# A change to a kernel

A Trainium2 kernel in raw Bass. Each change is traced through the code before it is run; then its result is given, and at the end why.

## The reference

~~~python
import numpy as np
import jax
import jax.numpy as jnp
def _softmax(x, axis=-1):
    return jax.nn.softmax(x, axis=axis)
def _gelu(x):
    return jax.nn.gelu(x, approximate=True)
def _silu(x):
    return jax.nn.silu(x)
def _sigmoid(x):
    return jax.nn.sigmoid(x)
def _layernorm(x, axis=-1, eps=1e-05):
    m = jnp.mean(x, axis=axis, keepdims=True)
    v = jnp.var(x, axis=axis, keepdims=True)
    return (x - m) / jnp.sqrt(v + eps)
def _scatter_add(tgt, idx, src, axis=0):
    return tgt.at[idx].add(src)
def _segment_sum(src, seg, n):
    return jax.ops.segment_sum(src, seg, n)
kernel_name = 'mk_macaron_d1_jaxref_r4_4f53df'
def setup_inputs(seed: int=0):
    np.random.seed(seed)
    _w = jnp.asarray
    def _L0_attn_setup():
        import jax, jax.numpy as jnp
        import numpy as np
        B, S, D, H, R = (8, 256, 256, 8, 32)
        DH = D // H
        def _lowrank(xh, U, V, b):
            t = jnp.einsum('bshd,hrd->bshr', xh, V)
            return jnp.einsum('bshr,hdr->bshd', t, U) + b
        key = jax.random.key(seed)
        ks = jax.random.split(key, 10)
        p = lambda k, shape: jax.random.normal(k, shape, dtype=jnp.float32) * 0.02
        return {'x': jax.random.normal(ks[0], (B, S, D), dtype=jnp.float32), 'Uq': p(ks[1], (H, DH, R)), 'Vq': p(ks[2], (H, R, DH)), 'bq': p(ks[3], (H, DH)), 'Uk': p(ks[4], (H, DH, R)), 'Vk': p(ks[5], (H, R, DH)), 'bk': p(ks[6], (H, DH)), 'Uv': p(ks[7], (H, DH, R)), 'Vv': p(ks[8], (H, R, DH)), 'bv': p(ks[9], (H, DH))}
    _L0_attn_in = _L0_attn_setup()
    def _L0_ffn_setup():
        import math
        import jax, jax.numpy as jnp
        import numpy as np
        B, T, D = (4, 1024, 256)
        H = 16
        HD = D // H
        CAP = int(1024 * 0.125)
        DFF = int(D * 4 * 2 / 3)
        EPS = 1e-06
        def rmsnorm(x, g):
            return x * jax.lax.rsqrt(jnp.mean(x * x, axis=-1, keepdims=True) + EPS) * g
        key = jax.random.key(seed)
        ks = jax.random.split(key, 9)
        s = lambda k, shape: jax.random.normal(k, shape, jnp.float32) * 0.02
        return {'x': jax.random.normal(ks[0], (B, T, D), jnp.float32), 'w_router': s(ks[1], (D,)), 'W_qkv': s(ks[2], (3 * D, D)), 'W_out': s(ks[3], (D, D)), 'g1': jnp.ones((D,), jnp.float32), 'g2': jnp.ones((D,), jnp.float32), 'W1': s(ks[4], (DFF, D)), 'W2': s(ks[5], (DFF, D)), 'W3': s(ks[6], (D, DFF))}
    _L0_ffn_in = _L0_ffn_setup()
    _d = {'L0_attn_x': _L0_attn_in['x'], 'L0_attn_Uq': _L0_attn_in['Uq'], 'L0_attn_Vq': _L0_attn_in['Vq'], 'L0_attn_bq': _L0_attn_in['bq'], 'L0_attn_Uk': _L0_attn_in['Uk'], 'L0_attn_Vk': _L0_attn_in['Vk'], 'L0_attn_bk': _L0_attn_in['bk'], 'L0_attn_Uv': _L0_attn_in['Uv'], 'L0_attn_Vv': _L0_attn_in['Vv'], 'L0_attn_bv': _L0_attn_in['bv'], 'L0_ffn_w_router': _L0_ffn_in['w_router'], 'L0_ffn_W_qkv': _L0_ffn_in['W_qkv'], 'L0_ffn_W_out': _L0_ffn_in['W_out'], 'L0_ffn_g1': _L0_ffn_in['g1'], 'L0_ffn_g2': _L0_ffn_in['g2'], 'L0_ffn_W1': _L0_ffn_in['W1'], 'L0_ffn_W2': _L0_ffn_in['W2'], 'L0_ffn_W3': _L0_ffn_in['W3']}
    _x0 = _d['L0_attn_x']
    _d['L0_attn_x'] = jax.random.normal(jax.random.fold_in(jax.random.key(seed), 1), (8, 2048, 256), dtype=_x0.dtype)
    del _x0
    return _d
def reference(L0_attn_x, L0_attn_Uq, L0_attn_Vq, L0_attn_bq, L0_attn_Uk, L0_attn_Vk, L0_attn_bk, L0_attn_Uv, L0_attn_Vv, L0_attn_bv, L0_ffn_w_router, L0_ffn_W_qkv, L0_ffn_W_out, L0_ffn_g1, L0_ffn_g2, L0_ffn_W1, L0_ffn_W2, L0_ffn_W3):
    def _L0_attn_ref(x, Uq, Vq, bq, Uk, Vk, bk, Uv, Vv, bv):
        import jax, jax.numpy as jnp
        import numpy as np
        B, S, D, H, R = (8, 256, 256, 8, 32)
        DH = D // H
        def _lowrank(xh, U, V, b):
            t = jnp.einsum('bshd,hrd->bshr', xh, V)
            return jnp.einsum('bshr,hdr->bshd', t, U) + b
        b_, s_, _ = x.shape
        xh = x.reshape(b_, s_, H, DH)
        q = _lowrank(xh, Uq, Vq, bq)
        k = _lowrank(xh, Uk, Vk, bk)
        v = _lowrank(xh, Uv, Vv, bv)
        scores = jnp.einsum('bqhd,bkhd->bhqk', q, k) / DH ** 0.5
        attn = jax.nn.softmax(scores, axis=-1)
        out = jnp.einsum('bhqk,bkhd->bqhd', attn, v)
        return out.reshape(b_, s_, D)
    def _L0_ffn_ref(x, w_router, W_qkv, W_out, g1, g2, W1, W2, W3):
        import math
        import jax, jax.numpy as jnp
        import numpy as np
        B, T, D = (4, 1024, 256)
        H = 16
        HD = D // H
        CAP = int(1024 * 0.125)
        DFF = int(D * 4 * 2 / 3)
        EPS = 1e-06
        def rmsnorm(x, g):
            return x * jax.lax.rsqrt(jnp.mean(x * x, axis=-1, keepdims=True) + EPS) * g
        Bq, Tq, Dq = x.shape
        scores = x @ w_router
        _, idx = jax.lax.top_k(scores, CAP)
        x_sel = jnp.take_along_axis(x, idx[:, :, None], axis=1)
        h = rmsnorm(x_sel, g1)
        qkv = (h @ W_qkv.T).reshape(Bq, CAP, 3, H, HD)
        q, k, v = jnp.moveaxis(qkv, 2, 0)
        att = jnp.einsum('bqhd,bkhd->bhqk', q, k) / math.sqrt(HD)
        mask = jnp.triu(jnp.ones((CAP, CAP), bool), 1)
        att = jnp.where(mask, -jnp.inf, att)
        att = jax.nn.softmax(att, axis=-1)
        o = jnp.einsum('bhqk,bkhd->bqhd', att, v).reshape(Bq, CAP, Dq)
        x_attn = o @ W_out.T
        h2 = rmsnorm(x_sel + x_attn, g2)
        x_ff = jax.nn.silu(h2 @ W1.T) * (h2 @ W2.T) @ W3.T
        x_proc = x_sel + x_attn + x_ff
        out = x.at[jnp.arange(Bq)[:, None], idx].set(x_proc)
        return out
    x = L0_attn_x
    x = x + 0.5 * _L0_ffn_ref(_layernorm(x, axis=-1), L0_ffn_w_router, L0_ffn_W_qkv, L0_ffn_W_out, L0_ffn_g1, L0_ffn_g2, L0_ffn_W1, L0_ffn_W2, L0_ffn_W3)
    x = x + _L0_attn_ref(_layernorm(x, axis=-1), L0_attn_Uq, L0_attn_Vq, L0_attn_bq, L0_attn_Uk, L0_attn_Vk, L0_attn_bk, L0_attn_Uv, L0_attn_Vv, L0_attn_bv)
    x = x + 0.5 * _L0_ffn_ref(_layernorm(x, axis=-1), L0_ffn_w_router, L0_ffn_W_qkv, L0_ffn_W_out, L0_ffn_g1, L0_ffn_g2, L0_ffn_W1, L0_ffn_W2, L0_ffn_W3)
    return x
_drawn_inputs = setup_inputs
def setup_inputs(seed=0):
    import zlib
    import numpy as np
    out = dict(_drawn_inputs(seed))
    spreads = {'L0_ffn_g1': (1.0, 0.6), 'L0_ffn_g2': (1.0, 0.6)}
    factors = {'L0_attn_Uq': 8.0,
     'L0_attn_Vq': 8.0,
     'L0_attn_bq': 8.0,
     'L0_attn_Uk': 8.0,
     'L0_attn_Vk': 8.0,
     'L0_attn_Uv': 8.0,
     'L0_attn_Vv': 8.0,
     'L0_attn_bv': 4.111,
     'L0_ffn_w_router': 8.0,
     'L0_ffn_W_qkv': 8.0,
     'L0_ffn_W_out': 8.0,
     'L0_ffn_W1': 8.0,
     'L0_ffn_W2': 8.0,
     'L0_ffn_W3': 8.0}
    for name, (base, spread) in spreads.items():
        noise = np.random.default_rng([zlib.crc32(name.encode()), seed]).standard_normal(out[name].shape)
        drawn = base * np.exp(spread * noise) if base else spread * noise
        out[name] = jnp.asarray(drawn.astype(out[name].dtype))
    for name, factor in factors.items():
        out[name] = (out[name] * factor).astype(out[name].dtype)
    return out
~~~

## The kernel

This version passes the check below. Parts that the changes do not touch are left out, as marked.

~~~python
from contextlib import ExitStack, contextmanager
import concourse.bass as bass
from concourse import mybir
P = 128
F32 = mybir.dt.float32
F32R = mybir.dt.float32r
U32 = mybir.dt.uint32
I32 = mybir.dt.int32
ALU = mybir.AluOpType
ACT = mybir.ActivationFunctionType
AX = mybir.AxisListType
B, S, D = 8, 2048, 256
T = S // P
H, DH = 8, 32
HG = P // DH
NG = H // HG
CAP = 128
FH, FD = 16, 16
DFF = 682
DFF_HALF = DFF // 2
DFF_TILES = (DFF + P - 1) // P
LN_EPS = 1e-5
RMS_EPS = 1e-6
LOWEST = -3.0e38
class Chain:
    def __init__(self, engine, semaphore, base=0):
        self.engine, self.semaphore, self.base, self.n = engine, semaphore, base, 0
    def step(self, instruction):
        self.n += 1
        instruction.then_inc(self.semaphore, 1)
        self.engine.wait_ge(self.semaphore, self.base + self.n)
        return instruction
@contextmanager
def cleared_semaphores(nc):
    used = []
    yield used
    nc.clear_and_free_semaphores(used)
    nc.all_engine_barrier()
def score_pass(nc, tag, x, add, w_router, y, scores):
    adding = add is not None
    with ExitStack() as ctx:
        used = ctx.enter_context(cleared_semaphores(nc))
        def sb(name, shape, dt=F32):
            return ctx.enter_context(nc.sbuf_tensor(f"{tag}_{name}", shape, dt))
        def sem(name):
            handle = nc.alloc_semaphore(f"{tag}_{name}")
            used.append(handle)
            return handle
        xb = sb("x", [P, 2, T, D])
        ab = sb("add", [P, 2, T, D]) if adding else None
        yb = sb("y", [P, 2, T, D])
        w = sb("w", [P, D])
# ... lines 53 to 60 left out
        pt = ctx.enter_context(nc.psum_tensor(f"{tag}_pt", [P, P], F32))
# ... lines 62 to 82 left out
            def load(i, k):
                b = 2 * i + k
                src = x[bass.ds(b * S, S), :].rearrange("(t p) d -> p t d", p=P)
                sp.dma_start(xb[:, k], src).then_inc(x_in[k], 16)
                if adding:
                    src = add[bass.ds(b * S, S), :].rearrange("(t p) d -> p t d", p=P)
                    sp.dma_start(ab[:, k], src).then_inc(a_in[k], 16)
# ... lines 90 to 96 left out
        @block.gpsimd
        def _(pool):
            nc.gpsimd.memset(ones[:], 1.0).then_inc(id_ready, 1)
            pool.wait_ge(id_ready, 1)
            nc.gpsimd.affine_select(out=ident[:], in_=ones[:], compare_op=ALU.is_equal, fill=0.0, base=0,
                                    pattern=[[-1, P]], channel_multiplier=1).then_inc(id_ready, 1)
            if adding:
                with pool.Fori(0, B // 2) as i:
                    for k in range(2):
                        pool.wait_ge(x_in[k], i * 16 + 16)
                        pool.wait_ge(a_in[k], i * 16 + 16)
                        for q in range(4):
                            t4 = slice(4 * q, 4 * q + 4)
# ... lines 110 to 176 left out
        def _(pe):
            pe.wait_ge(id_ready, 2)
            pe.wait_ge(scores_done, B)
            nc.tensor.transpose(pt[:], sall[:].rearrange("p b t -> p (b t)"), ident[:]).then_inc(transposed, 1)
def pick_tokens(nc, tag, scores, picked):
    with ExitStack() as ctx:
        used = ctx.enter_context(cleared_semaphores(nc))
        def sb(name, shape, dt=F32):
            return ctx.enter_context(nc.sbuf_tensor(f"{tag}_{name}", shape, dt))
        def sem(name):
            handle = nc.alloc_semaphore(f"{tag}_{name}")
            used.append(handle)
            return handle
# ... lines 190 to 197 left out
        pt = ctx.enter_context(nc.psum_tensor(f"{tag}_pt", [P, B], F32))
# ... lines 199 to 206 left out
        def _(sp):
            sp.dma_start(sc[:], scores.rearrange("(b t) p -> b (t p)", b=B)).then_inc(loaded, 16)
        @block.gpsimd
        def _(pool):
            nc.gpsimd.memset(ones[:], 1.0).then_inc(consts, 1)
            nc.gpsimd.iota(first_row_i[:], pattern=[[S, B]], base=0, channel_multiplier=0).then_inc(consts, 1)
            pool.wait_ge(consts, 2)
            nc.gpsimd.affine_select(out=ident[:], in_=ones[:], compare_op=ALU.is_equal, fill=0.0, base=0,
                                    pattern=[[-1, B]], channel_multiplier=1).then_inc(consts, 1)
            nc.gpsimd.tensor_copy(first_row[:], first_row_i[:]).then_inc(consts, 1)
# ... lines 217 to 232 left out
        def _(pe):
            pe.wait_ge(consts, 4)
            pe.wait_ge(indices_done, 1)
            nc.tensor.transpose(pt[:], indexf[:], ident[:]).then_inc(transposed, 1)
def routed_ffn(nc, tag, x, add, picked, w_qkvT, w_outT, g1, g2, w1T, w2T, w3T, y):
    adding = add is not None
    NB = 4
    ROUNDS = B // NB
    NC = D // P
    PAIRS = P // (2 * FD)
    GH = P // FD
    with ExitStack() as ctx:
        used = ctx.enter_context(cleared_semaphores(nc))
        def sb(name, shape, dt=F32):
            return ctx.enter_context(nc.sbuf_tensor(f"{tag}_{name}", shape, dt))
        def sem(name):
            handle = nc.alloc_semaphore(f"{tag}_{name}")
            used.append(handle)
            return handle
# ... lines 252 to 264 left out
        xs = sb("xs", [P, NB, D])
        ads = sb("ads", [P, NB, D]) if adding else None
        chosen = sb("chosen", [P, NB], U32)
        stats = sb("stats", [P, NB, 6])
# ... lines 269 to 289 left out
        ps = ctx.enter_context(nc.psum_tensor(f"{tag}_ps", [P, 8, 512], F32))
# ... lines 291 to 340 left out
        BANK_H = 4
        BANK_K, BANK_Q = 4, 6
        BANK_V = 0
        BANK_S = 0
        BANK_PT = 4
        BANK_O = 6
        BANK_W = 0
        BANK_H2 = 2
        def bank_up(s):
            return 4 * ((s + 1) % 2)
        block = ctx.enter_context(nc.Block())
        @block.sync
        def _(sp):
            sp.dma_start(wqkv[:], w_qkvT.rearrange("(c p) n -> p c n", p=P)).then_inc(weights_in, 16)
            sp.dma_start(wout[:], w_outT.rearrange("(c p) n -> p c n", p=P)).then_inc(weights_in, 16)
            sp.dma_start(w1[:], w1T.rearrange("(c p) n -> p c n", p=P)).then_inc(weights_in, 16)
            sp.dma_start(w2[:], w2T.rearrange("(c p) n -> p c n", p=P)).then_inc(weights_in, 16)
            full = DFF // P
            sp.dma_start(w3[:, 0:full, :], w3T[0:full * P, :].rearrange("(c p) n -> p c n", p=P)
                         ).then_inc(weights_in, 16)
            sp.dma_start(w3[0:DFF - full * P, full, :], w3T[full * P:DFF, :]).then_inc(weights_in, 16)
            sp.dma_start(gain[:, 0, :], g1).then_inc(weights_in, 16)
            sp.dma_start(gain[:, 1, :], g2).then_inc(weights_in, 16)
        WEIGHTS = 8 * 16
        @block.gpsimd
        def _(pool):
            own = Chain(pool, consts)
            own.step(nc.gpsimd.memset(ones[:], 1.0))
            own.step(nc.gpsimd.memset(zeros[:], 0.0))
# ... lines 370 to 373 left out
            nc.gpsimd.affine_select(out=head_half[:], in_=ones[:, 0:GH], compare_op=ALU.is_ge, fill=0.0, base=0,
                                    pattern=[[-FD, GH]], channel_multiplier=1).then_inc(consts, 1)
            pool.wait_ge(consts, 5)
            nc.gpsimd.affine_select(out=head_of[:], in_=head_half[:], compare_op=ALU.is_ge, fill=0.0, base=FD - 1,
                                    pattern=[[FD, GH]], channel_multiplier=-1).then_inc(consts, 1)
            with pool.Fori(0, ROUNDS) as i:
                def at(s):
                    return i * NB + s + 1
                pool.wait_ge(row_done, i * NB)
                nc.gpsimd.tensor_copy(chosen[:], picked[:, bass.ds(i * NB, NB)]).then_inc(chosen_done, 1)
                pool.wait_ge(chosen_done, i + 1)
                pool.sem_inc(gather_turn, 1)
                for s in range(NB):
                    index = chosen[:, s:s + 1]
# ... lines 388 to 394 left out
                if adding:
                    for s in range(NB):
                        pool.wait_ge(x_in[s], i * 32 + 32)
                        nc.gpsimd.tensor_tensor(xs[:, s, :], xs[:, s, :], ads[:, s, :],
                                                ALU.add).then_inc(rows_ready, 1)
                def shift(s):
                    pool.wait_ge(max_done, at(s))
                    nc.gpsimd.tensor_tensor(att[:, s], att[:, s], rowmax[:, s].unsqueeze(2).to_broadcast([P, FH, P]),
                                            ALU.subtract).then_inc(shifted_done, 1)
                def normalize(s):
                    pool.wait_ge(recip_done, at(s))
                    nc.gpsimd.tensor_tensor(att[:, s], att[:, s], rowsum[:, s].unsqueeze(2).to_broadcast([P, FH, P]),
                                            ALU.mult).then_inc(probs_done, 1)
# ... lines 408 to 412 left out
                for s in range(NB):
                    pool.wait_ge(row_done, at(s))
                    pool.sem_inc(scatter_turn, 1)
                    index = chosen[:, s:s + 1]
                    nc.gpsimd.indirect_dma_start(
                        out=y, out_offset=bass.IndirectOffsetOnAxis(ap=index, axis=0), in_=row[:, s, :],
                        in_offset=None).then_inc(row_out, 16)
                    pool.wait_ge(row_out, at(s) * 16)
        @block.vector
        def _(dve):
# ... lines 423 to 427 left out
            with dve.Fori(0, ROUNDS) as i:
                own = Chain(dve, dve_own, i * ROUND_STEPS + 1)
                def at(s):
                    return i * NB + s + 1
                def c(n):
                    return sm[:, n, :]
                def newton(r, var, scratch, out, done):
                    own.step(nc.vector.tensor_tensor(c(scratch), c(r), c(r), ALU.mult))
                    own.step(nc.vector.tensor_tensor(c(scratch), c(scratch), c(var), ALU.mult))
                    own.step(nc.vector.tensor_scalar(c(scratch), c(scratch), -0.5, 1.5, ALU.mult, ALU.add))
                    nc.vector.tensor_tensor(c(out), c(r), c(scratch), ALU.mult).then_inc(done, 1)
                    dve.wait_ge(done, i + 1)
                for s in range(NB):
                    if adding:
                        dve.wait_ge(rows_ready, at(s))
                    else:
                        dve.wait_ge(x_in[s], i * 16 + 16)
                    last = nc.vector.bn_stats(stats[:, s, :], xs[:, s, :])
# ... lines 446 to 500 left out
                def gate(s):
                    u = bank_up(s)
                    dve.wait_ge(tanh_done, at(s))
                    own.step(nc.vector.scalar_tensor_tensor(
                        act1[:, s % 2].rearrange("p (n f) -> p n f", n=2), sig[:, s % 2].rearrange("p (n f) -> p n f", n=2),
                        1.0, ps[:, u:u + 2, 0:DFF_HALF], ALU.add, ALU.mult))
                    if s >= 2:
                        dve.wait_ge(gated_turned, at(s - 2))
                    nc.vector.scalar_tensor_tensor(
                        gated[:, s % 2].rearrange("p (n f) -> p n f", n=2), act1[:, s % 2].rearrange("p (n f) -> p n f", n=2),
                        0.5, ps[:, u + 2:u + 4, 0:DFF_HALF], ALU.mult, ALU.mult).then_inc(gated_done, 1)
                def final_row(s):
                    u = bank_up(s)
                    dve.wait_ge(down_done, at(s))
                    own.step(nc.vector.tensor_tensor(proc[:, s, :], ps[:, u + 2, 0:D], xr[:, s, :], ALU.add))
                    nc.vector.scalar_tensor_tensor(row[:, s, :], proc[:, s, :], 0.5, xs[:, s, :],
                                                   ALU.mult, ALU.add).then_inc(row_done, 1)
# ... lines 518 to 528 left out
                def at(s):
                    return i * NB + s + 1
# ... lines 531 to 572 left out
                def tanh(s):
                    act.wait_ge(up_done, at(s))
                    u = bank_up(s)
                    if s >= 2:
                        act.wait_ge(gated_done, at(s - 2))
                    nc.scalar.activation(sig[:, s % 2].rearrange("p (n f) -> p n f", n=2), ps[:, u:u + 2, 0:DFF_HALF],
                                         ACT.Tanh, scale=0.5).then_inc(tanh_done, 1)
                def copy_gatedT(s):
                    u = bank_up(s)
                    act.wait_ge(gated_turned, at(s))
                    if s >= 2:
                        act.wait_ge(down_done, at(s - 2))
                    nc.scalar.copy(gatedT[:, s % 2, 0:4, :].rearrange("p a t -> p (a t)"), ps[:, u, :])
                    nc.scalar.copy(gatedT[:, s % 2, 4, :], ps[:, u + 1, 0:P])
                    nc.scalar.copy(gatedT[0:DFF - 5 * P, s % 2, 5, :], ps[0:DFF - 5 * P, u + 1, P:2 * P]
                                   ).then_inc(gatedT_done, 1)
# ... lines 589 to 599 left out
                def at(s):
                    return i * NB + s + 1
# ... lines 602 to 668 left out
                def up(s):
                    u = bank_up(s)
                    if s >= 2:
                        pe.wait_ge(row_done, at(s - 2))
                    for w, bank in ((w1, u), (w2, u + 2)):
                        for n in range(2):
                            for c in range(NC):
                                last = nc.tensor.matmul(ps[:, bank + n, 0:DFF_HALF], hT[:, c, s, :],
                                                        w[:, c, n * DFF_HALF:(n + 1) * DFF_HALF], start=(c == 0),
                                                        stop=(c == NC - 1))
                    last.then_inc(up_done, 1)
# ... lines 680 to 699 left out
ROUND_STEPS = 48
def project(nc, tag, x, lowrank, biases, v_bias, qk, v_dram):
    with ExitStack() as ctx:
        used = ctx.enter_context(cleared_semaphores(nc))
        def sb(name, shape, dt=F32):
            return ctx.enter_context(nc.sbuf_tensor(f"{tag}_{name}", shape, dt))
        def sem(name):
            handle = nc.alloc_semaphore(f"{tag}_{name}")
            used.append(handle)
            return handle
        NQ = 4
        TQ = T // NQ
# ... lines 712 to 725 left out
        pT = ctx.enter_context(nc.psum_tensor(f"{tag}_pT", [P, NG, 512], F32))
        pqk = ctx.enter_context(nc.psum_tensor(f"{tag}_pqk", [P, 2 * NG, 512], F32))
        pv = ctx.enter_context(nc.psum_tensor(f"{tag}_pv", [P, 2, 512], F32))
# ... lines 729 to 750 left out
        FACTORS = 2 * 3 * H * 16 + 3 * 16
        OWN = 10
        block = ctx.enter_context(nc.Block())
        @block.gpsimd
        def _(pool):
            nc.gpsimd.memset(ones[:], 1.0).then_inc(consts, 1)
            pool.wait_ge(consts, 1)
            nc.gpsimd.affine_select(out=ident[:], in_=ones[:], compare_op=ALU.is_equal, fill=0.0, base=0,
                                    pattern=[[-1, P]], channel_multiplier=1).then_inc(consts, 1)
# ... lines 760 to 770 left out
            def load(i, k):
                src = x[bass.ds((i * 2 + k) * S, S), :].rearrange("(t p) d -> p t d", p=P)
                sp.dma_start(xb[:, k], src).then_inc(x_in[k], 16)
            def store(i, k, n):
                at = (i * 2 + k) * NQ + n + 1
                tok = slice(n * TQ * P, (n + 1) * TQ * P)
                dst = qk[bass.ds(i * 2 + k, 1)].rearrange("a part g c s -> part c (a g) s")
                sp.wait_ge(hi_done, at * 4)
                sp.dma_start(dst[0, :, :, tok], hi[:, n % 2].bitcast(F32)).then_inc(hi_out[n % 2], 16)
                sp.wait_ge(lo_done, at * 4)
                sp.dma_start(dst[1, :, :, tok], lo[:, n % 2].bitcast(F32)).then_inc(lo_out[n % 2], 16)
                sp.wait_ge(v_copied, at * 2)
                sp.dma_start(v_dram[bass.ds((i * 2 + k) * S + n * TQ * P, TQ * P), :]
                             .rearrange("(t p) d -> p t d", p=P), v[:, n % 2]).then_inc(v_out[n % 2], 16)
# ... lines 785 to 797 left out
        def _(dve):
# ... lines 799 to 803 left out
            with dve.Fori(0, B // 2) as i:
                for k in range(2):
# ... lines 806 to 828 left out
                    for n in range(NQ):
                        at = b * NQ + n
                        dve.wait_ge(hi_done, at * 4)
                        if n >= 2:
                            dve.wait_ge(lo_out[n % 2], (i * 2 + k) * 32 + (n // 2) * 16)
                            dve.wait_ge(v_out[n % 2], (i * 2 + k) * 32 + (n // 2) * 16)
                        else:
                            dve.wait_ge(lo_out[n % 2], (i * 2 + k) * 32)
                            dve.wait_ge(v_out[n % 2], (i * 2 + k) * 32)
# ... lines 838 to 857 left out
                    def normal(n):
                        for t in range(n * TQ, (n + 1) * TQ):
                            nc.scalar.activation(xb[:, k, t, :], xb[:, k, t, :], ACT.Identity,
                                                 scale=sm[:, 6, t:t + 1], bias=sm[:, 7, t:t + 1]).then_inc(xh_done, 1)
# ... lines 862 to 875 left out
        def _(pe):
# ... lines 877 to 885 left out
            with pe.Fori(0, B // 2) as i:
                for k in range(2):
                    b = i * 2 + k
                    def turn(n):
                        for t in range(TQ):
                            if t == 0 or n == 0:
                                pe.wait_ge(xh_done, b * T + n * TQ + TQ)
                            for g in range(NG):
                                last = nc.tensor.transpose(pT[:, g, t * P:(t + 1) * P],
                                                           xb[:, k, n * TQ + t, g * P:(g + 1) * P], ident[:])
                        last.then_inc(turned, 1)
                    turn(0)
                    for n in range(NQ):
                        at = b * NQ + n
                        pe.wait_ge(xT_copied, at * NG + NG)
                        if n + 1 < NQ:
                            turn(n + 1)
                        for m in range(2 * NG):
                            pe.wait_ge(lo_done, (at - 1) * 4 + m + 1) if n > 0 else pe.wait_ge(lo_done, at * 4)
                            nc.tensor.matmul(pqk[:, m, :], w[:, m // NG, m % NG, :], xT[:, n % 2, m % NG, :],
                                             start=True, stop=True).then_inc(qk_done, 1)
                        pe.wait_ge(v_copied, at * 2)
                        for t in range(TQ):
                            for g in range(NG):
                                last = nc.tensor.matmul(pv[:, t // 2, (t % 2) * D + g * P:(t % 2) * D + (g + 1) * P],
                                                        xT[:, n % 2, g, t * P:(t + 1) * P], w[:, 2, g, :],
                                                        start=True, stop=True)
                        last.then_inc(v_done, 1)
def attend(nc, tag, qk, v_dram, out):
    UQ = 512
    NU = S // UQ
    NC = S // P
    QT = UQ // P
    TILES = NC * HG
    BU = NG * NU
    STACK = 3 * DH
    RING = 4 * HG
    PV_LAG = 6
    LEAD = 4 * NC // HG
    NQB = 4
    pool_chunks = [c for c in range(NC) if SUMMED_BY[c] == "P"]
    dve_chunks = [c for c in range(NC) if SUMMED_BY[c] == "D"]
    raw_chunks = [c for c in range(NC) if SUMMED_BY[c] == "R"]
    SCALE = float(DH) ** -0.5
    with ExitStack() as ctx:
        used = ctx.enter_context(cleared_semaphores(nc))
        def sb(name, shape, dt=F32):
            return ctx.enter_context(nc.sbuf_tensor(f"{tag}_{name}", shape, dt))
        def psum(name, shape):
            return ctx.enter_context(nc.psum_tensor(f"{tag}_{name}", shape, F32))
        def sem(name):
            handle = nc.alloc_semaphore(f"{tag}_{name}")
            used.append(handle)
            return handle
        qs = sb("qs", [STACK + 1, NQB, HG, UQ], F32R)
        ks = sb("ks", [STACK + 1, NG, HG, S], F32R)
        v = sb("v", [P, NG, NC, P])
        probs = sb("probs", [P, RING, UQ])
        pool_sum = sb("pool_sum", [P, 2, HG, UQ])
        dve_sum = sb("dve_sum", [P, 2, HG, UQ])
        part_max = sb("part_max", [P, HG, QT, 2])
        neg_max = sb("neg_max", [P, HG, QT])
        max_row = sb("max_row", [QT, HG, P], F32R)
        ones = sb("ones", [P, P])
        ident = sb("ident", [P, P])
        oT = sb("oT", [P, UQ])
        zT = sb("zT", [P, UQ])
        rz = sb("rz", [P, QT, HG])
        o = sb("o", [P, 2, QT, HG, DH])
        ps_max = psum("ps_max", [P, 2, 2, 512])
        ps_s = psum("ps_s", [P, 2, UQ])
        ps_acc = psum("ps_acc", [P, UQ])
        ps_misc = psum("ps_misc", [P, 512])
        load_turn = sem("load_turn")
        consts = sem("consts")
        ones_row = sem("ones_row")
        q_in = [sem(f"q_in{n}") for n in range(NQB)]
        k_in = [sem(f"k_in{n}") for n in range(NG)]
        v_in = [sem(f"v_in{n}") for n in range(NG)]
        max_scores = sem("max_scores")
        part_max_done = sem("part_max_done")
        neg_max_done = sem("neg_max_done")
        max_turned = sem("max_turned")
        max_row_done = sem("max_row_done")
        max_in = [sem(f"max_in{h}") for h in range(HG)]
        scores = sem("scores")
        exp_done = sem("exp_done")
        pv_done = sem("pv_done")
        pool_added = sem("pool_added")
        dve_added = sem("dve_added")
        z_done = sem("z_done")
        oT_done = sem("oT_done")
        zT_done = sem("zT_done")
# ... lines 979 to 987 left out
        def _(sp):
            def load_q(b, un):
                g, u, k = un // NU, un % NU, un % NQB
                src = qk[bass.ds(b, 1)].rearrange("a part g (h d) s -> part g d (a h) s", h=HG)
                cols = slice(u * UQ, (u + 1) * UQ)
                for r, part in enumerate((0, 1, 0)):
                    sp.dma_start(qs[r * DH:(r + 1) * DH, k].bitcast(F32), src[part, g, :, :, cols]
                                 ).then_inc(q_in[k], 16)
            def load_kv(b, g):
                src = qk[bass.ds(b, 1)].rearrange("a part g (h d) s -> part g d (a h) s", h=HG)
                for r, part in enumerate((0, 0, 1)):
                    sp.dma_start(ks[r * DH:(r + 1) * DH, g].bitcast(F32), src[part, NG + g]).then_inc(k_in[g], 16)
                sp.dma_start(v[:, g], v_dram[bass.ds(b * S, S), g * P:(g + 1) * P]
                             .rearrange("(c p) d -> p c d", p=P)).then_inc(v_in[g], 16)
            def max_rows(b, un):
                n = b * BU + un + 1
                for h in range(HG):
                    sp.wait_ge(max_row_done, n * HG + h + 1)
                    sp.dma_start(qs[STACK:STACK + 1, (un + 1) % NQB, h, :].bitcast(F32)
                                 .rearrange("a (t q) -> a t q", t=QT),
                                 max_row[:, h, :].bitcast(F32)).then_inc(max_in[h], 16)
# ... lines 1009 to 1014 left out
            def batch(b, after):
                for un in range(BU):
                    sp.wait_ge(scores, (b * BU + un) * TILES)
                    sp.sem_inc(load_turn, 1)
                    ahead = un + 3
                    load_q(b if ahead < BU else after, ahead % BU)
                    if un == NU:
                        sp.wait_ge(pv_done, (b * BU + un) * TILES)
                        sp.sem_inc(load_turn, 1)
                        load_kv(after, 0)
                    max_rows(b, un)
                sp.wait_ge(pv_done, (b + 1) * BU * TILES)
                sp.sem_inc(load_turn, 1)
                load_kv(after, 1)
            with sp.Fori(0, B - 1) as b:
                batch(b, b + 1)
            batch(B - 1, 0)
            for k in range(NQB):
                units = [u for u in range(B * BU + 3) if u % NQB == k]
                sp.wait_ge(q_in[k], len(units) * 48)
            for g in range(NG):
                sp.wait_ge(k_in[g], (B + 1) * 48)
                sp.wait_ge(v_in[g], (B + 1) * 16)
            for h in range(HG):
                sp.wait_ge(max_in[h], (B * BU + 1) * 16)
        @block.gpsimd
        def _(pool):
            nc.gpsimd.memset(ones[:], 1.0).then_inc(consts, 1)
            pool.wait_ge(consts, 1)
            nc.gpsimd.affine_select(out=ident[:], in_=ones[:], compare_op=ALU.is_equal, fill=0.0, base=0,
                                    pattern=[[-1, P]], channel_multiplier=1).then_inc(consts, 1)
            with pool.Fori(0, B) as b:
                for un in range(BU):
                    unit = b * BU + un
                    acc = pool_sum[:, un % 2]
                    for n, c in enumerate(pool_chunks[1:]):
                        for h in range(HG):
                            j = c * HG + h
                            pool.wait_ge(exp_done, unit * TILES + j + 1)
                            if n == 0:
                                if un >= 2:
                                    pool.wait_ge(z_done, unit - 1)
                                else:
                                    pool.wait_ge(z_done, b * BU)
                                first = probs[:, (pool_chunks[0] * HG + h) % RING]
                            else:
                                pool.wait_ge(pool_added, unit * adds_pool + (n - 1) * HG + h + 1)
                                first = acc[:, h]
                            nc.gpsimd.tensor_tensor(acc[:, h], first, probs[:, j % RING], ALU.add
                                                    ).then_inc(pool_added, 1)
        @block.vector
        def _(dve):
            nc.vector.memset(ks[STACK:STACK + 1].bitcast(F32), 1.0).then_inc(ones_row, 1)
            def part_max_of(unit, m):
                h, t, half = m // (2 * QT), m // 2 % QT, m % 2
                if m % (2 * QT) == 0:
                    dve.wait_ge(neg_max_done, (unit - 1) * HG + h + 1) if not isinstance(unit, int) or unit > 0 else None
                dve.wait_ge(max_scores, (unit * TILES // 2 if isinstance(unit, int) else unit * (TILES // 2)) + m + 1)
                nc.vector.reduce_max(part_max[:, h, t, half:half + 1], ps_max[:, m % 2], AX.XY
                                     ).then_inc(part_max_done, 1)
                if m % (2 * QT) == 2 * QT - 1:
                    dve.wait_ge(part_max_done, unit * (TILES // 2) + m + 1)
                    if not isinstance(unit, int) or unit > 0:
                        dve.wait_ge(max_turned, (unit - 1) * HG + h + 1)
                    nc.vector.tensor_reduce(neg_max[:, h], part_max[:, h], AX.X, ALU.max, negate=True
                                            ).then_inc(neg_max_done, 1)
            for m in range(TILES // 2):
                part_max_of(0, m)
            for m in range(LEAD // 2):
                part_max_of(1, m)
            with dve.Fori(0, B) as b:
                for un in range(BU):
                    unit = b * BU + un
                    def add(c, h):
                        j = c * HG + h
                        acc = dve_sum[:, un % 2, h]
                        dve.wait_ge(exp_done, unit * TILES + j + 1)
                        k = dve_chunks.index(c) - 1
                        if k == 0:
                            if un >= 2:
                                dve.wait_ge(z_done, unit - 1)
                            else:
                                dve.wait_ge(z_done, b * BU)
                            first = probs[:, (dve_chunks[0] * HG + h) % RING]
                        else:
                            dve.wait_ge(dve_added, unit * adds_dve + (k - 1) * HG + h + 1)
                            first = acc
                        nc.vector.tensor_tensor(acc, first, probs[:, j % RING], ALU.add).then_inc(dve_added, 1)
                    def invert(prev):
                        dve.wait_ge(z_turned, prev + 1)
                        dve.wait_ge(o_done, prev)
                        nc.vector.reciprocal(rz[:], ps_misc[:].rearrange("p (t h d) -> p t h d", t=QT, h=HG)[:, :, :, 0]
                                             ).then_inc(rz_done, 1)
                    def normalize(prev, k):
                        dve.wait_ge(rz_done, prev + 1)
                        dve.wait_ge(o_turned, prev + 1)
                        if k >= 2:
                            dve.wait_ge(o_out[k % 2], b * BU * 8 + (k // 2) * 16)
                        else:
                            dve.wait_ge(o_out[k % 2], b * BU * 8)
                        nc.vector.tensor_tensor(
                            o[:, k % 2], ps_misc[:].rearrange("p (t h d) -> p t h d", t=QT, h=HG),
                            rz[:].unsqueeze(3).to_broadcast([P, QT, HG, DH]), ALU.mult).then_inc(o_done, 1)
                    for j in range(TILES):
                        if j % 2 == 1:
                            m = (j + LEAD) // 2
                            if m < TILES // 2:
                                part_max_of(unit + 1, m)
                            else:
                                part_max_of(unit + 2, m - TILES // 2)
                        if un > 0 and j == CLOSE_AT + 5:
                            invert(unit - 1)
                        if un > 0 and j == CLOSE_AT + 9:
                            normalize(unit - 1, un - 1)
                        c, h = divmod(j - 4, HG)
                        if c in dve_chunks[1:]:
                            add(c, h)
                    for j in range(TILES, TILES + 4):
                        c, h = divmod(j - 4, HG)
                        if c in dve_chunks[1:]:
                            add(c, h)
                invert(b * BU + BU - 1)
                normalize(b * BU + BU - 1, BU - 1)
        @block.scalar
        def _(act):
            def row_of_max(unit, h):
                act.wait_ge(max_turned, unit * HG + h + 1)
                act.wait_ge(max_in[h], unit * 16)
                nc.scalar.copy(max_row[:, h, :], ps_misc[0:QT, 0:P]).then_inc(max_row_done, 1)
            for h in range(HG):
                row_of_max(0, h)
            with act.Fori(0, B) as b:
                for un in range(BU):
                    unit = b * BU + un
                    def free(j):
                        act.wait_ge(pv_done, unit * TILES + j - RING + 1)
                        c, h = divmod(j - RING, HG)
                        before = 1 if c < 0 else 0
                        c %= NC
                        if c in pool_chunks:
                            n = max(pool_chunks.index(c), 1)
                            act.wait_ge(pool_added, (unit - before) * adds_pool + (n - 1) * HG + h + 1)
                        elif c in dve_chunks:
                            n = max(dve_chunks.index(c), 1)
                            act.wait_ge(dve_added, (unit - before) * adds_dve + (n - 1) * HG + h + 1)
                        else:
                            act.wait_ge(z_done, unit + 1 - before)
                    def copy_acc(n):
                        act.wait_ge(pv_done, n * TILES)
                        act.wait_ge(o_turned, n - 1)
                        nc.scalar.copy(oT[:], ps_acc[:]).then_inc(oT_done, 1)
                    def copy_z(n):
                        act.wait_ge(z_done, n)
                        act.wait_ge(z_turned, n - 1)
                        nc.scalar.copy(zT[:], ps_misc[:]).then_inc(zT_done, 1)
                    def store(n, k):
                        g, u = k // NU, k % NU
                        act.wait_ge(o_done, n)
                        act.dma_start(out[bass.ds(b * S + u * UQ, UQ), g * P:(g + 1) * P]
                                      .rearrange("(t p) c -> p t c", p=P),
                                      o[:, k % 2].rearrange("p t h d -> p t (h d)")).then_inc(o_out[k % 2], 16)
                    for j in range(TILES):
                        act.wait_ge(scores, unit * TILES + j + 1)
                        if un > 0 or j >= RING:
                            free(j)
                        elif j == 0:
                            act.wait_ge(z_done, unit)
                        nc.scalar.activation(probs[:, j % RING], ps_s[:, j % 2], ACT.Exp, scale=SCALE
                                             ).then_inc(exp_done, 1)
                        if un > 0:
                            if j == PV_LAG:
                                copy_acc(unit)
                            if j == CLOSE_AT + 2:
                                copy_z(unit)
                            if j == CLOSE_AT + 14:
                                store(unit, un - 1)
                        if j in MAX_AT:
# ... lines 1192 to 1198 left out
        def _(pe):
            def score_for_max(unit, un, m):
                h, t, c = m // (4 * QT), m // 4 % QT, m % 4
                g = un % BU // NU
                if m % 2 == 0:
                    p = unit * (TILES // 2) + m // 2
                    if not (isinstance(unit, int) and p < 2):
                        pe.wait_ge(part_max_done, p - 1)
                last = nc.tensor.matmul(ps_max[:, m // 2 % 2, m % 2], qs[0:STACK, un % NQB, h, t * P:(t + 1) * P],
                                        ks[0:STACK, g, h, c * 512:(c + 1) * 512], start=True, stop=True)
                if m % 2 == 1:
                    last.then_inc(max_scores, 1)
            def turn_max(unit, h, first=False):
                pe.wait_ge(neg_max_done, unit * HG + h + 1)
                nc.tensor.transpose(ps_misc[0:QT, 0:P], neg_max[:, h], ident[:]).then_inc(max_turned, 1)
            pe.wait_ge(consts, 2)
            pe.wait_ge(ones_row, 1)
            pe.wait_ge(q_in[0], 48)
            pe.wait_ge(k_in[0], 48)
            for m in range(TILES):
                score_for_max(0, 0, m)
            pe.wait_ge(q_in[1], 48)
            for h in range(HG):
                if h > 0:
                    pe.wait_ge(max_row_done, h)
                turn_max(0, h)
            for m in range(LEAD):
                score_for_max(1, 1, m)
            with pe.Fori(0, B) as b:
                for un in range(BU):
                    unit = b * BU + un
                    g, u = un // NU, un % NU
                    def pv(n, k, j):
                        c, h = divmod(j, HG)
                        pe.wait_ge(exp_done, n * TILES + j + 1)
                        if j == 0:
                            pe.wait_ge(oT_done, n)
                        nc.tensor.matmul(ps_acc[h * DH:(h + 1) * DH, :], v[:, k // NU, c, h * DH:(h + 1) * DH],
                                         probs[:, j % RING], start=(c == 0), stop=(c == NC - 1)).then_inc(pv_done, 1)
                    def sum_keys(n, k):
                        pe.wait_ge(pool_added, n * adds_pool + adds_pool)
                        pe.wait_ge(dve_added, n * adds_dve + adds_dve)
                        parts = [pool_sum[:, k % 2], dve_sum[:, k % 2]]
                        count = len(parts) + len(raw_chunks)
                        for i in range(count):
                            for h in range(HG):
                                if i < len(parts):
                                    src = parts[i][:, h]
                                else:
                                    src = probs[:, (raw_chunks[i - len(parts)] * HG + h) % RING]
                                last = nc.tensor.matmul(ps_misc[h * DH:(h + 1) * DH, :], ones[:, 0:DH], src,
                                                        start=(i == 0), stop=(i == count - 1))
                        last.then_inc(z_done, 1)
                    def turn_z(n):
                        pe.wait_ge(zT_done, n)
                        for t in range(QT):
                            last = nc.tensor.transpose(ps_misc[:, t * P:(t + 1) * P], zT[:, t * P:(t + 1) * P], ident[:])
                        last.then_inc(z_turned, 1)
                    def turn_o(n):
                        pe.wait_ge(rz_done, n)
                        pe.wait_ge(oT_done, n)
                        for t in range(QT):
                            last = nc.tensor.transpose(ps_misc[:, t * P:(t + 1) * P], oT[:, t * P:(t + 1) * P], ident[:])
                        last.then_inc(o_turned, 1)
                    if u == 0:
                        pe.wait_ge(v_in[g], b * 16 + 16)
                    pvs = []
                    for j in range(TILES):
                        c, h = divmod(j, HG)
                        if j < HG:
                            pe.wait_ge(max_in[h], unit * 16 + 16)
                        pe.wait_ge(exp_done, unit * TILES + j - 1) if j > 1 or un > 0 else pe.wait_ge(exp_done, unit * TILES)
                        nc.tensor.matmul(ps_s[:, j % 2], ks[:, g, h, c * P:(c + 1) * P], qs[:, un % NQB, h, :],
                                         start=True, stop=True).then_inc(scores, 1)
                        m = j + LEAD
                        if m == TILES:
                            k2 = (un + 2) % NQB
                            n2 = un + 2
                            pe.wait_ge(q_in[k2], (b * (BU // NQB) + n2 // NQB + 1) * 48)
                            if n2 % NU == 0:
                                pe.wait_ge(k_in[n2 // NU % NG], (b + n2 // BU + 1) * 48)
                        if m < TILES:
                            score_for_max(unit + 1, un + 1, m)
                        else:
                            score_for_max(unit + 2, un + 2, m - TILES)
                        if j >= PV_LAG:
                            pv(unit, un, j - PV_LAG)
                        elif un > 0:
                            pv(unit - 1, un - 1, TILES - PV_LAG + j)
                        if un > 0:
                            if j == CLOSE_AT:
                                pe.wait_ge(max_row_done, unit * HG + HG)
                                sum_keys(unit - 1, un - 1)
                            if j == CLOSE_AT + 4:
                                turn_z(unit)
                            if j == CLOSE_AT + 7:
                                turn_o(unit)
                        if j in MAX_AT:
                            i = MAX_AT.index(j)
                            if i == 0:
                                pe.wait_ge(o_done, unit)
                            else:
                                pe.wait_ge(max_row_done, (unit + 1) * HG + i)
                            turn_max(unit + 1, i)
                for j in range(TILES - PV_LAG, TILES):
                    pv(b * BU + BU - 1, BU - 1, j)
                pe.wait_ge(max_row_done, (b * BU + BU) * HG + HG)
                sum_keys(b * BU + BU - 1, BU - 1)
                turn_z(b * BU + BU)
                turn_o(b * BU + BU)
SUMMED_BY = "PPDPPDPPPDPPPPDR"
CLOSE_AT = 10
MAX_AT = (26, 30, 36, 54)
def macaron_block(nc, x, qU, qVt, qb, kU, kVt, kb, vU, vVt, vb, w_router, w_qkvT, w_outT, g1, g2, w1T, w2T, w3T,
                  out):
    after_ffn = nc.dram_tensor("after_ffn", [B * S, D], F32).ap()
    attention = nc.dram_tensor("attention", [B * S, D], F32).ap()
    scores = nc.dram_tensor("router_scores", [P, P], F32).ap()
    qk = nc.dram_tensor("qk_parts", [B, 2, 2 * NG, P, S], F32).ap()
    v_dram = nc.dram_tensor("v_tokens", [B * S, D], F32).ap()
    ffn_weights = (w_qkvT, w_outT, g1, g2, w1T, w2T, w3T)
    with nc.sbuf_tensor("picked", [P, B], U32) as picked:
        score_pass(nc, "s1", x, None, w_router, after_ffn, scores)
        pick_tokens(nc, "t1", scores, picked[:])
        routed_ffn(nc, "f1", x, None, picked[:], *ffn_weights, after_ffn)
        project(nc, "pr", after_ffn, [(qU, qVt), (kU, kVt), (vU, vVt)], [qb, kb], vb, qk, v_dram)
        attend(nc, "at", qk, v_dram, attention)
        score_pass(nc, "s2", after_ffn, attention, w_router, out, scores)
        pick_tokens(nc, "t2", scores, picked[:])
        routed_ffn(nc, "f2", after_ffn, attention, picked[:], *ffn_weights, out)
def kernel(L0_attn_x, L0_attn_Uq, L0_attn_Vq, L0_attn_bq, L0_attn_Uk, L0_attn_Vk, L0_attn_bk, L0_attn_Uv, L0_attn_Vv,
           L0_attn_bv, L0_ffn_w_router, L0_ffn_W_qkv, L0_ffn_W_out, L0_ffn_g1, L0_ffn_g2, L0_ffn_W1, L0_ffn_W2,
           L0_ffn_W3):
    import numpy as np
    import concourse.bacc as bacc
    from concourse.bass_utils import run_bass_kernel_spmd
    def columns(a):
        return np.ascontiguousarray(np.asarray(a).reshape(-1, P).T)
    def turned(a):
        return np.ascontiguousarray(np.swapaxes(np.asarray(a), -1, -2))
    arrays = {
        "x": np.ascontiguousarray(np.asarray(L0_attn_x).reshape(B * S, D)),
        "qU": turned(L0_attn_Uq), "qV": np.ascontiguousarray(L0_attn_Vq), "qb": columns(L0_attn_bq),
        "kU": turned(L0_attn_Uk), "kV": np.ascontiguousarray(L0_attn_Vk), "kb": columns(L0_attn_bk),
        "vU": turned(L0_attn_Uv), "vV": np.ascontiguousarray(L0_attn_Vv),
# ... lines 1344 to 1350 left out
    args = [nc.dram_tensor(f"in_{n}", a.shape, mybir.dt.from_np(a.dtype), kind="ExternalInput").ap()
            for n, a in arrays.items()]
    out = nc.dram_tensor("out", [B * S, D], F32, kind="ExternalOutput").ap()
# ... lines 1354 to 1357 left out
~~~

## The check

Each version is built for the chip and then run in the instruction-level simulator with its race detector on. The run must end, and the outputs must be finite and agree with the reference within bounds. A version can fail by a data race, a semaphore race, a deadlock, NaN or inf, wrong values, a read of memory that it has not written, or a refusal by the build. The simulator fills memory that was never written with NaN and refuses most reads of bytes that still belong to an earlier tile.

## Change 1, to the kernel above

~~~diff
--- before.py
+++ after.py
@@ -919,7 +919,7 @@
     TILES = NC * HG
     BU = NG * NU
     STACK = 3 * DH
-    RING = 4 * HG
+    RING = 8 * HG
     PV_LAG = 6
     LEAD = 4 * NC // HG
     NQB = 4
@@ -941,8 +941,8 @@
         ks = sb("ks", [STACK + 1, NG, HG, S], F32R)
         v = sb("v", [P, NG, NC, P])
         probs = sb("probs", [P, RING, UQ])
-        pool_sum = sb("pool_sum", [P, 2, HG, UQ])
-        dve_sum = sb("dve_sum", [P, 2, HG, UQ])
+        pool_sum = sb("pool_sum", [P, HG, UQ])
+        dve_sum = sb("dve_sum", [P, HG, UQ])
         part_max = sb("part_max", [P, HG, QT, 2])
         neg_max = sb("neg_max", [P, HG, QT])
         max_row = sb("max_row", [QT, HG, P], F32R)
@@ -1046,16 +1046,13 @@
             with pool.Fori(0, B) as b:
                 for un in range(BU):
                     unit = b * BU + un
-                    acc = pool_sum[:, un % 2]
+                    acc = pool_sum
                     for n, c in enumerate(pool_chunks[1:]):
                         for h in range(HG):
                             j = c * HG + h
                             pool.wait_ge(exp_done, unit * TILES + j + 1)
                             if n == 0:
-                                if un >= 2:
-                                    pool.wait_ge(z_done, unit - 1)
-                                else:
-                                    pool.wait_ge(z_done, b * BU)
+                                pool.wait_ge(z_done, unit)
                                 first = probs[:, (pool_chunks[0] * HG + h) % RING]
                             else:
                                 pool.wait_ge(pool_added, unit * adds_pool + (n - 1) * HG + h + 1)
@@ -1087,14 +1084,11 @@
                     unit = b * BU + un
                     def add(c, h):
                         j = c * HG + h
-                        acc = dve_sum[:, un % 2, h]
+                        acc = dve_sum[:, h]
                         dve.wait_ge(exp_done, unit * TILES + j + 1)
                         k = dve_chunks.index(c) - 1
                         if k == 0:
-                            if un >= 2:
-                                dve.wait_ge(z_done, unit - 1)
-                            else:
-                                dve.wait_ge(z_done, b * BU)
+                            dve.wait_ge(z_done, unit)
                             first = probs[:, (dve_chunks[0] * HG + h) % RING]
                         else:
                             dve.wait_ge(dve_added, unit * adds_dve + (k - 1) * HG + h + 1)
@@ -1126,11 +1120,11 @@
                             invert(unit - 1)
                         if un > 0 and j == CLOSE_AT + 9:
                             normalize(unit - 1, un - 1)
-                        c, h = divmod(j - 4, HG)
+                        c, h = divmod(j - ADD_LAG, HG)
                         if c in dve_chunks[1:]:
                             add(c, h)
-                    for j in range(TILES, TILES + 4):
-                        c, h = divmod(j - 4, HG)
+                    for j in range(TILES, TILES + ADD_LAG):
+                        c, h = divmod(j - ADD_LAG, HG)
                         if c in dve_chunks[1:]:
                             add(c, h)
                 invert(b * BU + BU - 1)
@@ -1238,7 +1232,7 @@
                     def sum_keys(n, k):
                         pe.wait_ge(pool_added, n * adds_pool + adds_pool)
                         pe.wait_ge(dve_added, n * adds_dve + adds_dve)
-                        parts = [pool_sum[:, k % 2], dve_sum[:, k % 2]]
+                        parts = [pool_sum, dve_sum]
                         count = len(parts) + len(raw_chunks)
                         for i in range(count):
                             for h in range(HG):
@@ -1306,8 +1300,9 @@
                 sum_keys(b * BU + BU - 1, BU - 1)
                 turn_z(b * BU + BU)
                 turn_o(b * BU + BU)
-SUMMED_BY = "PPDPPDPPPDPPPPDR"
-CLOSE_AT = 10
+SUMMED_BY = "PPDPPDPPPDPPDPRR"
+ADD_LAG = 8
+CLOSE_AT = 12
 MAX_AT = (26, 30, 36, 54)
 def macaron_block(nc, x, qU, qVt, qb, kU, kVt, kb, vU, vVt, vb, w_router, w_qkvT, w_outT, g1, g2, w1T, w2T, w3T,
                   out):
~~~

### Trace

1. The diff, in order.
 - `RING` goes from 4*4 = 16 to 8*4 = 32. This touches `probs`, every `% RING`, and `free(j)`.
 - `pool_sum` and `dve_sum` lose their dimension of 2 and become [128, 4, 512].
 - Pool: `acc = pool_sum`; the first add of a unit waits `z_done >= unit`.
 - DVE: `acc = dve_sum[:, h]`, with the same new wait; the lag 4 becomes `ADD_LAG`.
 - PE: `parts = [pool_sum, dve_sum]`.
 - Constants: new `SUMMED_BY`, `ADD_LAG = 8`, `CLOSE_AT` 10 to 12.

2. Does SBUF still hold it? Bytes per partition: `qs` 32768, `ks` 65536, `v` 16384, `probs` 65536, the two sums 8192 each. Together 196608. The small ones: `part_max` 128, `neg_max` 64, `max_row` 2048, `ones` 512, `ident` 512, `oT` 2048, `zT` 2048, `rz` 64, `o` 4096, which is 11520. With `picked` at 32 the total is 208160. The Trainium skill's SBUF page gives about 208 KiB usable, so about 4,700 bytes remain. The earlier passes free their tensors when their `ExitStack` closes. PSUM is unchanged.

3. Chunk ownership. "PPDPPDPPPDPPDPRR" gives pool [0,1,3,4,6,7,8,10,11,13], DVE [2,5,9,12], raw [14,15]: 10+4+2 = 16, each chunk once. Pool makes 9*4 = 36 adds a unit (40 before) and DVE 12. The definitions of `adds_pool` and `adds_dve` are in the left-out lines 979 to 987. The chunk lists themselves are computed from `SUMMED_BY`; whether the add counts follow them is not visible, and the verdict does not assume a fault there.

4. Names and operand forms. `acc[:, h]` on Pool indexes a tensor handle to [128, 512]; `parts[i][:, h]` does the same for PE. On DVE `acc` is already the slice and is not indexed again. `first` and `probs[:, j % RING]` have the same shape. All adds read and write SBUF, so Pool touches no PSUM. `ADD_LAG` is a module name, set before `attend` is called.

5. Can PE still be reading a sum when the next unit overwrites it? In unit 3 (b = 0), Pool's first writes are chunk 1, j = 4..7, each after `pool.wait_ge(z_done, unit)`, so z_done >= 3. That third increment is on the last matmul of `sum_keys(2, 2)`, and the tensor engine page says matmuls complete in program order, so every read of `pool_sum` is over. DVE's first write, chunk 5, has the same wait. For un = 0, b = 1 the value is 8, reached by the close after the `un` loop. For unit 0 it is 0. Single buffering is ordered.

6. Read-after-write inside the sums: Pool's later adds wait `unit*adds_pool + (n-1)*HG + h + 1`, the preceding add of that head; DVE has the analogous wait. `sum_keys` waits for all of both counts before reading.

7. Slot reuse within a unit. Tile j replaces tile j-32, and 64 % 32 = 0 keeps slots aligned between units.
 - j = 32: `free` gives c = 0, n = max(0,1) = 1, so it waits for the chunk-1 add, the one that reads chunk 0.
 - j = 40: c = 2, a DVE chunk, n = 1: it waits for the chunk-5 add, which reads chunk 2.
 - j = 52: c = 5, the same add.
 - j = 63: c = 7, h = 3, pool index 5, waits for its add.
 PE's read is covered by `pv_done >= unit*64 + j - 31`.

8. Reuse across units, un > 0. j = 0: divmod(-32, 4) gives c = -8, so before = 1, c = 8, pool index 6, previous unit's add. j = 4: chunk 9, DVE index 2. j = 16: chunk 12, DVE index 3. j = 24..31: chunks 14 and 15, raw, `z_done >= unit`. `sum_keys(unit - 1)` reads slots (14*4+h) % 32 = 24..27 and 28..31, exactly those guarded.

9. Does un = 0 leave a gap, since j < 32 now skips `free`? At j == 0 the wait is z_done >= 8b. That increment follows, on PE, the last pv of the previous unit and the waits for all its pool and DVE adds. All 32 slots are free, not only 16. From j = 32 on, `free` runs with before = 0.

10. Could the tighter z_done wait make a cycle? PE reaches `sum_keys` at j = 12 needing exp_done 64*unit + 11 and the previous unit's adds. ScalarE tiles 0..11 need only adds of previous chunks 8, 9 and 10. Those Pool and DVE adds need previous exps and the previous z_done, so nothing there needs the current unit's sums. ScalarE first needs a current-unit add at j = 32, long after PE j = 12. Its wait at j = 24 for z_done also lies behind PE 12.

11. DVE's program order. Adds now fall at steps 28..31 (chunk 5), 44..47 (chunk 9) and 56..59 (chunk 12). Steps 64..71 map to chunks 14 and 15, which are not DVE's, so nothing is lost. PE at even j needs `part_max_done` from DVE step j-3; adds before that step need exp tiles at most about j-12. At step 28 z_done depends on PE 12. No loop.

12. The moved close on `ps_misc`. PE 12 writes the sums after `max_row_done >= unit*4 + 4`, the previous unit's last row copy. ScalarE copies after tile 14; PE 16 transposes after `zT_done`; DVE 17 inverts after `z_turned`; PE 19 writes after `rz_done`; DVE 21 normalizes after `o_turned`; PE 26 turns a maximum only after `o_done >= unit`. DVE 17 needs max scores up to PE 17, and DVE 21 up to PE 21, both available before PE blocks at 19 and 26. ScalarE stores at j = 26 after `o_done`, supplied by DVE 21, which needs neither that store nor PE 26. The left-out lines 1192 to 1198 hold the ScalarE body at `MAX_AT` and the tail; the diff does not alter them.

13. Are the maxima in time? `neg_max` for h = 1, 2, 3 of the next unit comes at DVE steps 15, 31, 47; PE asks at 30, 36, 54. The DVE adds at 28..30 sit before step 31 but need only exp tiles 20..22 and PE 12. This closes.

14. Weighing. No race, cycle or lost chunk was found, and space fits with about 4,700 bytes spare. The riskiest new access is the single-buffered `pool_sum` write at chunk 1, closed by `pool.wait_ge(z_done, unit)`; next is the raw pair of slots, closed by `act.wait_ge(z_done, unit + 1 - before)`. What remains uncertain is the unseen add counts and the narrow space. The forecast is a pass.

Verdict before the run: it passes the check (chance of passing: 91 in 100).

### Result

The version passed the check.

## Why change 1 passed

A near version gave wrong values:

~~~text
output 0 (8, 2048, 256): relative error 2.570e-01 (under 2e-2 is asked for); farthest at (2, 155, 186): 100.15631103515625 for 0.9599829316139221
~~~

From that version to this one (the hunks that bear on the fault; 7 others are left out):

~~~diff
--- before.py
+++ after.py
@@ -920,5 +920,5 @@
     BU = NG * NU
     STACK = 3 * DH
-    RING = 5 * HG
+    RING = 8 * HG
     PV_LAG = 6
     LEAD = 4 * NC // HG
~~~

The easiest break is reuse of `probs` from unit to unit. A tile goes to `j % RING`, with `j` restarting at 0, while `free(j)` waits for the readers of tile `j - RING`, continuing into the previous unit. The two agree only if `TILES` (64) is a multiple of `RING`. `RING = 8 * HG` gives 64 % 32 = 0, so the tile waited for is the one in the slot.

The near version has `RING = 5 * HG`, and 64 % 20 = 4. For `un > 0`, tile 0 goes to slot 0, which holds the previous unit's tile 60, but `free(0)` waits only for tile 44. The loss is certain: at `j` = 2, PE waits for `exp_done` of `unit * TILES + 1`, so tile 0 is already written when `pv` then reads slot 0 as tile 60. Tiles 61 to 63 go the same way, and `sum_keys` later takes raw chunk 15 from those slots. Those waits order the overwrite before the read, which fits a message of wrong values (relative error 2.570e-01) and not a race. The rule comes from the code.

The single sum buffers hold through `z_done >= unit`, incremented by the last matmul of `sum_keys`. That matmul reads a raw chunk and is issued after those that read the sums; that matmuls complete in program order is the tensor engine page's rule.

The trace in hindsight. The forecast was right. Step 7 decided it with "64 % 32 = 0 keeps slots aligned between units", the condition the near version lacks; step 8 then checked the raw slots 24 to 31 against their wait, and steps 5 and 9 closed the single sum buffers and the skipped `free` for `un = 0`. The recount gives 208160 bytes used, 36 Pool and 12 DVE adds a unit. Step 3 rested on left-out lines for `adds_pool` and `adds_dve`, and step 12 left the ScalarE body at `MAX_AT` unread; the pass settles the counts and the narrow SBUF space for the build and simulator. A run on a chip is not run.

To carry over. When a ring's length changes and its slot comes from an index that restarts each unit, check that the unit's tile count is a multiple of the length, or that each reuse wait names the tile really in that slot. Run the first tiles of a second unit by hand.
